# Evacuation of the output projection's PSUM tiles in the node stage, regrouped by bank, with the matching semaphore counts

A Trainium2 kernel in raw Bass, reviewed for correctness before it was run.

## The reference

~~~python
import numpy as np
import jax
import jax.numpy as jnp
def _softmax(x, axis=-1):
    return jax.nn.softmax(x, axis=axis)
def _gelu(x):
    return jax.nn.gelu(x, approximate=True)
def _silu(x):
    return jax.nn.silu(x)
def _sigmoid(x):
    return jax.nn.sigmoid(x)
def _layernorm(x, axis=-1, eps=1e-05):
    m = jnp.mean(x, axis=axis, keepdims=True)
    v = jnp.var(x, axis=axis, keepdims=True)
    return (x - m) / jnp.sqrt(v + eps)
def _scatter_add(tgt, idx, src, axis=0):
    return tgt.at[idx].add(src)
def _segment_sum(src, seg, n):
    return jax.ops.segment_sum(src, seg, n)
kernel_name = 'mk_gnn_resnorm_d2_gnn_r8_fbbfc9'
def setup_inputs(seed: int=0):
    np.random.seed(seed)
    _w = jnp.asarray
    def _rec_inputs():
        import jax
        import jax.numpy as jnp
        _gk = jax.random.key(seed)
        x = -0.0003713 + 1 * jax.random.normal(jax.random.fold_in(_gk, 1), (12500, 256), jnp.float32)
        src = jax.random.randint(jax.random.fold_in(_gk, 2), (200000,), 0, 12500, jnp.int32)
        dst = jax.random.randint(jax.random.fold_in(_gk, 3), (200000,), 0, 12500, jnp.int32)
        _o = jnp.argsort(dst, stable=True)
        src = src[_o]
        dst = dst[_o]
        edge_attr_3 = 0.000669165 + 0.999965 * jax.random.normal(jax.random.fold_in(_gk, 11), (200000, 3), jnp.float32)
        edge_type_64 = jax.random.randint(jax.random.fold_in(_gk, 13), (200000,), 0, 64, jnp.int32)
        return (x, src, dst, edge_attr_3, edge_type_64)
    x, src, dst, edge_attr_3, edge_type_64 = _rec_inputs()
    def _L0_gnn_setup():
        import jax, jax.numpy as jnp
        import numpy as np
        N_NODES = 6250
        N_EDGES = 62500
        IN_DIM = 256
        HID = 64
        HEADS = 4
        N_REL = 64
        key = jax.random.key(seed)
        ks = jax.random.split(key, 16)
        s = 0.02
        return {'node_features': jax.random.normal(ks[0], (N_NODES, IN_DIM), jnp.float32), 'edge_index': jax.random.randint(ks[1], (2, N_EDGES), 0, N_NODES, jnp.int32), 'edge_relations': jax.random.randint(ks[2], (N_EDGES,), 0, N_REL, jnp.int32), 'query_emb': jax.random.normal(ks[3], (IN_DIM,), jnp.float32), 'Wq': jax.random.normal(ks[4], (IN_DIM, HID * HEADS), jnp.float32) * s, 'bq': jnp.zeros((HID * HEADS,), jnp.float32), 'Wk': jax.random.normal(ks[5], (IN_DIM, HID * HEADS), jnp.float32) * s, 'bk': jnp.zeros((HID * HEADS,), jnp.float32), 'Wv': jax.random.normal(ks[6], (IN_DIM, HID * HEADS), jnp.float32) * s, 'bv': jnp.zeros((HID * HEADS,), jnp.float32), 'rel_w': jax.random.normal(ks[7], (N_REL, HID), jnp.float32) * s, 'Wo': jax.random.normal(ks[8], (HID * HEADS, IN_DIM), jnp.float32) * s, 'bo': jnp.zeros((IN_DIM,), jnp.float32), 'gamma': jnp.ones((IN_DIM,), jnp.float32), 'beta': jnp.zeros((IN_DIM,), jnp.float32)}
    _L0_gnn_all = _L0_gnn_setup()
    _L0_gnn_in = {k: v for k, v in _L0_gnn_all.items() if k in ('query_emb', 'Wq', 'bq', 'Wk', 'bk', 'Wv', 'bv', 'rel_w', 'Wo', 'bo', 'gamma', 'beta')}
    del _L0_gnn_all
    def _L1_gnn_setup():
        import jax, jax.numpy as jnp
        import numpy as np
        N = 6250
        H = 256
        E = 100000
        F = 3
        DIST_SCALE = 4.0
        LN_EPS = 1e-05
        key = jax.random.key(seed)
        ks = jax.random.split(key, 8)
        x = jax.random.normal(ks[0], (N, H), dtype=jnp.float32)
        edge_index = jax.random.randint(ks[1], (2, E), 0, N, dtype=jnp.int64)
        edge_attr = jax.random.normal(ks[2], (E, F), dtype=jnp.float32)
        W1 = jax.random.normal(ks[3], (H, H), dtype=jnp.float32) * 0.02
        b1 = jnp.zeros((H,), dtype=jnp.float32)
        W2 = jax.random.normal(ks[4], (H, H), dtype=jnp.float32) * 0.02
        b2 = jnp.zeros((H,), dtype=jnp.float32)
        gamma = jnp.ones((H,), dtype=jnp.float32)
        beta = jnp.zeros((H,), dtype=jnp.float32)
        return {'x': x, 'edge_index': edge_index, 'edge_attr': edge_attr, 'W1': W1, 'b1': b1, 'W2': W2, 'b2': b2, 'gamma': gamma, 'beta': beta}
    _L1_gnn_all = _L1_gnn_setup()
    _L1_gnn_in = {k: v for k, v in _L1_gnn_all.items() if k in ('W1', 'b1', 'W2', 'b2', 'gamma', 'beta')}
    del _L1_gnn_all
    return {'x': x, 'src': src, 'dst': dst, 'edge_attr_3': edge_attr_3, 'edge_type_64': edge_type_64, 'L0_gnn_query_emb': _L0_gnn_in['query_emb'], 'L0_gnn_Wq': _L0_gnn_in['Wq'], 'L0_gnn_bq': _L0_gnn_in['bq'], 'L0_gnn_Wk': _L0_gnn_in['Wk'], 'L0_gnn_bk': _L0_gnn_in['bk'], 'L0_gnn_Wv': _L0_gnn_in['Wv'], 'L0_gnn_bv': _L0_gnn_in['bv'], 'L0_gnn_rel_w': _L0_gnn_in['rel_w'], 'L0_gnn_Wo': _L0_gnn_in['Wo'], 'L0_gnn_bo': _L0_gnn_in['bo'], 'L0_gnn_gamma': _L0_gnn_in['gamma'], 'L0_gnn_beta': _L0_gnn_in['beta'], 'L1_gnn_W1': _L1_gnn_in['W1'], 'L1_gnn_b1': _L1_gnn_in['b1'], 'L1_gnn_W2': _L1_gnn_in['W2'], 'L1_gnn_b2': _L1_gnn_in['b2'], 'L1_gnn_gamma': _L1_gnn_in['gamma'], 'L1_gnn_beta': _L1_gnn_in['beta']}
def reference(x, src, dst, edge_attr_3, edge_type_64, L0_gnn_query_emb, L0_gnn_Wq, L0_gnn_bq, L0_gnn_Wk, L0_gnn_bk, L0_gnn_Wv, L0_gnn_bv, L0_gnn_rel_w, L0_gnn_Wo, L0_gnn_bo, L0_gnn_gamma, L0_gnn_beta, L1_gnn_W1, L1_gnn_b1, L1_gnn_W2, L1_gnn_b2, L1_gnn_gamma, L1_gnn_beta):
    import jax
    import jax.numpy as jnp
    def _L0_gnn_ref(node_features, edge_index, edge_relations, query_emb, Wq, bq, Wk, bk, Wv, bv, rel_w, Wo, bo, gamma, beta):
        import jax, jax.numpy as jnp
        import numpy as np
        N_NODES = 6250
        N_EDGES = 62500
        IN_DIM = 256
        HID = 64
        HEADS = 4
        N_REL = 64
        N = node_features.shape[0]
        D = rel_w.shape[1]
        H = Wq.shape[1] // D
        enh = node_features + 0.1 * query_emb[None, :]
        Q = (enh @ Wq + bq).reshape(N, H, D)
        K = (enh @ Wk + bk).reshape(N, H, D)
        V = (enh @ Wv + bv).reshape(N, H, D)
        src, dst = (edge_index[0], edge_index[1])
        rel = rel_w[edge_relations]
        mod_k = K[src] + 0.2 * rel[:, None, :]
        scores = jnp.einsum('ehd,ehd->eh', Q[dst], mod_k) / D ** 0.5
        seg_max = jax.ops.segment_max(scores, dst, num_segments=N)
        ex = jnp.exp(scores - seg_max[dst])
        denom = jax.ops.segment_sum(ex, dst, num_segments=N)
        w = ex / denom[dst]
        agg = jax.ops.segment_sum(w[:, :, None] * V[src], dst, num_segments=N)
        deg = jax.ops.segment_sum(jnp.ones((src.shape[0],), jnp.float32), dst, num_segments=N)
        msgs = jnp.where(deg[:, None, None] > 0, agg, V)
        out = msgs.reshape(N, H * D) @ Wo + bo
        x = out + node_features
        mu = jnp.mean(x, axis=-1, keepdims=True)
        var = jnp.var(x, axis=-1, keepdims=True)
        return (x - mu) / jnp.sqrt(var + 1e-05) * gamma + beta
    def _L1_gnn_ref(x, edge_index, edge_attr, W1, b1, W2, b2, gamma, beta):
        import jax, jax.numpy as jnp
        import numpy as np
        N = 6250
        H = 256
        E = 100000
        F = 3
        DIST_SCALE = 4.0
        LN_EPS = 1e-05
        src = edge_index[0]
        dst = edge_index[1]
        n_nodes = x.shape[0]
        feat = edge_attr.astype(jnp.float32)
        feat_norm = jnp.sqrt(jnp.sum(feat * feat, axis=1) + 1e-12)
        w = jnp.exp(-DIST_SCALE * feat_norm).astype(x.dtype)
        w = jnp.maximum(w, 0.0)
        weighted = x[src] * w[:, None]
        agg = jax.ops.segment_sum(weighted, dst, num_segments=n_nodes)
        wsum = jax.ops.segment_sum(w, dst, num_segments=n_nodes)
        agg = agg / jnp.maximum(wsum, 1e-06)[:, None]
        h = jax.nn.gelu(jnp.dot(agg, W1.T) + b1, approximate=False)
        msg = jnp.dot(h, W2.T) + b2
        y = x + msg
        mu = jnp.mean(y, axis=-1, keepdims=True)
        var = jnp.mean(jnp.square(y - mu), axis=-1, keepdims=True)
        return (y - mu) * jax.lax.rsqrt(var + LN_EPS) * gamma + beta
    edge_index = jnp.stack([src, dst])
    x = _layernorm(x + _L0_gnn_ref(x, edge_index, edge_type_64, L0_gnn_query_emb, L0_gnn_Wq, L0_gnn_bq, L0_gnn_Wk, L0_gnn_bk, L0_gnn_Wv, L0_gnn_bv, L0_gnn_rel_w, L0_gnn_Wo, L0_gnn_bo, L0_gnn_gamma, L0_gnn_beta), axis=-1)
    x = _layernorm(x + _L1_gnn_ref(x, edge_index, edge_attr_3, L1_gnn_W1, L1_gnn_b1, L1_gnn_W2, L1_gnn_b2, L1_gnn_gamma, L1_gnn_beta), axis=-1)
    return x
_drawn_inputs = setup_inputs
def setup_inputs(seed=0):
    import zlib
    import numpy as np
    out = dict(_drawn_inputs(seed))
    spreads = {'L0_gnn_bq': (0.0, 0.8),
     'L0_gnn_bk': (0.0, 2.0),
     'L0_gnn_bv': (0.0, 0.509),
     'L0_gnn_bo': (0.0, 0.1),
     'L0_gnn_gamma': (1.0, 0.2),
     'L0_gnn_beta': (0.0, 0.1),
     'L1_gnn_b1': (0.0, 0.8),
     'L1_gnn_b2': (0.0, 0.1),
     'L1_gnn_gamma': (1.0, 0.2),
     'L1_gnn_beta': (0.0, 0.1)}
    factors = {'edge_attr_3': 4.128,
     'L0_gnn_query_emb': 8.0,
     'L0_gnn_Wq': 8.0,
     'L0_gnn_Wk': 8.0,
     'L0_gnn_Wv': 3.999,
     'L0_gnn_rel_w': 47.702,
     'L0_gnn_Wo': 2.698,
     'L1_gnn_W1': 3.635,
     'L1_gnn_W2': 3.223}
    for name, (base, spread) in spreads.items():
        noise = np.random.default_rng([zlib.crc32(name.encode()), seed]).standard_normal(out[name].shape)
        drawn = base * np.exp(spread * noise) if base else spread * noise
        out[name] = jnp.asarray(drawn.astype(out[name].dtype))
    for name, factor in factors.items():
        out[name] = (out[name] * factor).astype(out[name].dtype)
    return out
~~~

## The kernel before

This version failed with a data race:

~~~text
PsumBankConflict: PSUM bank conflict (core 0): DVE READ(ps_o_n0) and the earlier PE WRITE(ps_o_n0) both use PSUM bank 4, partitions 0-31, and nothing orders them: the earlier instruction is PE instruction #5778 and engine DVE is only synchronized with PE instructions through #5775. Two engines may not access one 2048-byte PSUM bank within the same 32-partition quadrant at the same time, reads included and whether or not their bytes overlap (here partitions 0-127 on PE and 0-127 on DVE): the bank is one single-ported RAM per partition and the hardware does not arbitrate. On trn2 the NEFF runs to completion and NRT reports TRAINIUM_NC_ERROR_TYPE_PSUM_COLLISION (NRT_EXEC_COMPLETED_WITH_ERR, code 1004), a colliding read can return corrupted data and a colliding Activation or DVE write is mostly dropped; measured for every pairing of a PE write, an Activation read or write and a DVE read or write in one block, clean across quadrants and across banks. Order the two with a semaphore wait, or put them on different banks. (neuron-cc's scheduler fences such pairs, in a pass concourse does not run; Tile serializes the accesses to each PSUM bank.)
Prior Instruction I-3649 :  PE Matmult out=[dt.float32@ps_o_n0_set+256:[[2048, 128], [1, 256]]] in=[dt.float32@wa_n0_set+256:[[512, 128], [1, 256]], dt.float32@scores_set+4608:[[6656, 128], [1, 128]]] start_tensor_calc=False stop_tensor_calc=True tile_size=(128, 128) tile_position=(0, 0)  update:S[out_done_n0]++1
[cut]
~~~

Parts that the change does not touch are left out, as marked.

~~~python
from contextlib import ExitStack
import concourse.bass as bass
from concourse import mybir
F32 = mybir.dt.float32
BF16 = mybir.dt.bfloat16
I32 = mybir.dt.int32
ALU = mybir.AluOpType
ACT = mybir.ActivationFunctionType
AX = mybir.AxisListType
ENGINE = mybir.EngineType
P = 128
N = 12500
E = 200000
D = 256
HEADS = 4
HD = D // HEADS
REL = 64
FC = D // P
NODE_TILES = -(-N // P)
NPAD = NODE_TILES * P
LAST_ROWS = N - (NODE_TILES - 1) * P
EDGE_TILES = -(-E // P)
GROUPS = -(-(EDGE_TILES + NODE_TILES - 1) // P)
STEPS = GROUPS * P
SLOTS = GROUPS * P
FULL_ROWS = E // SLOTS
TAIL = E - FULL_ROWS * SLOTS
FIELDS = 4
BODY = 16
HALF = BODY // 2
ITERS = STEPS // BODY
BATCH = 7
BATCHES = NODE_TILES // BATCH
PAIRS = BATCHES // 2
ACCW = D + HEADS
PAD_DST = 30000.0
NEG = -1.0e30
EPS = 1e-5
SCALE = HD ** -0.5
# ... lines 40 to 48 left out
def gnn_kernel(nc, x, src, dst, edge_attr, edge_type, query, wq, bq, wk, bk, wv, bv, rel_w, wo, bo, gamma0, beta0,
               w1, b1, w2, b2, gamma1, beta1, out):
    top = ExitStack()
    def sem(name):
        return top.enter_context(nc.semaphore(name))
    def tile(ctx, name, shape, dt=F32):
        return ctx.enter_context(nc.sbuf_tensor(name, shape, dt))
    def bank(ctx, name, shape, dt=F32):
        return ctx.enter_context(nc.psum_tensor(name, shape, dt))
# ... lines 58 to 74 left out
    rec_d = nc.dram_tensor("edge_records", [STEPS, FIELDS * P], F32).ap()
    match_d = nc.dram_tensor("match_rows", [STEPS, 2 * P], BF16).ap()
    k_d = nc.dram_tensor("k_rows", [NPAD, D], F32).ap()
    v_d = nc.dram_tensor("v_rows", [NPAD, D], F32).ap()
    x1_d = nc.dram_tensor("x1_rows", [NPAD, D], F32).ap()
    with top:
# ... lines 81 to 108 left out
        with ExitStack() as ctx:
# ... lines 110 to 144 left out
            with nc.Block() as block:
# ... lines 146 to 188 left out
                def _(v):
# ... lines 190 to 242 left out
                    ch.after(nc.vector.tensor_tensor(tile_f[:], jt[:, :, 1], step_q[:], ALU.add))
                    nc.vector.tensor_scalar(tile_i[:], tile_f[:], 0.0, float(STEPS - 1), ALU.max, ALU.min).then_inc(cnt_ready, 1)
                    for c in range(4):
                        w = STEPS // 4
                        nc.vector.tensor_scalar(step_node[0:1, c * w:(c + 1) * w], ps_row[0:1, c, 0:w],
                                                float(NODE_TILES - 1), None, ALU.min)
                    dve_total[0] = ch.n
                @block.tensor
# ... lines 251 to 577 left out
        with ExitStack() as ctx:
# ... lines 579 to 592 left out
            by_group = scores[:].rearrange("p (q g) h -> p g h q", g=GROUPS)
            units = [(h, g0, min(4, GROUPS - g0)) for h in range(HEADS) for g0 in range(0, GROUPS, 4)]
            per_head = len(units) // HEADS
            with nc.Block() as block:
# ... lines 597 to 698 left out
                    def _(v):
                        nc.vector.memset(ring[:, :, D:D + 1], 1.0).then_inc(ones_set, 1)
                        nc.vector.memset(acc_flat, 0.0).then_inc(cleared, 1)
                        v.wait_ge(cleared, 1)
                        def match(it, g):
                            for u in range(4 * g, 4 * g + 4):
                                s = it * BODY + u
                                if layer == 0:
                                    nc.vector.tensor_scalar(onehot[:, u % 8], col_id[:], dst_rel[:, bass.DynSlice(s, 1)], None,
                                                            ALU.is_equal).then_inc(onehot_ready, 1)
                                else:
                                    nc.vector.tensor_scalar(onehot[:, u % 8], col_id[:], dst_rel[:, bass.DynSlice(s, 1)],
                                                            dist_w[:, bass.DynSlice(s, 1)], ALU.is_equal, ALU.mult).then_inc(onehot_ready, 1)
                            if layer == 0:
                                w = scores[:, bass.DynSlice(it * BODY + 4 * g, 4), :]
                                half = (g % 2) * 4
                                for u in range(4 * g, 4 * g + 4):
                                    v.wait_ge(gathered[u], base + it * 16 + 16)
                                nc.vector.tensor_copy(weighed[:, half:half + 4, D:ACCW], w).then_inc(w_copied, 1)
                                nc.vector.tensor_tensor(
                                    weighed[:, half:half + 4, 0:D].rearrange("p s (h d) -> p s h d", d=HD),
                                    ring[:, 4 * g:4 * g + 4, 0:D].rearrange("p s (h d) -> p s h d", d=HD),
                                    w.unsqueeze(3).to_broadcast([P, 4, HEADS, HD]), ALU.mult).then_inc(weighed_ready, 1)
                        def add(n, u, node, first=False):
                            v.wait_ge(summed, n + 1)
                            if not first:
                                v.wait_ge(added, n)
                            part = node_acc[:, bass.DynSlice(node, 1), 0:wide]
                            nc.vector.tensor_tensor(part, part, ps_sum[:, u % 8, 0:wide].unsqueeze(1), ALU.add).then_inc(added, 1)
                        match(0, 0)
                        for g in range(1, 4):
                            match(0, g)
                            nodes = load_nodes(ENGINE.DVE, 4 * (g - 1), 4)
                            for k in range(4):
                                u = 4 * (g - 1) + k
                                add(u, u, nodes[k], first=u == 0)
                        with v.Fori(1, ITERS) as it:
                            for g in range(4):
                                match(it, g)
                                if g % 2 == 0:
                                    nodes = load_nodes(ENGINE.DVE, it * BODY + 4 * g - 4, 8)
                                for k in range(4):
                                    u = 4 * (g - 1) + k
                                    add(it * BODY + u, u % BODY, nodes[(g % 2) * 4 + k])
                        nodes = load_nodes(ENGINE.DVE, STEPS - 4, 4)
                        for k in range(4):
                            add(STEPS - 4 + k, BODY - 4 + k, nodes[k])
                    @block.tensor
                    def _(pe):
                        if layer == 1:
                            pe.wait_ge(ones_set, 1)
                        def sums(it, first=False):
                            for u in range(BODY):
                                n = it * BODY + u
                                pe.wait_ge(onehot_ready, n + 1)
                                if layer == 0 and u % 4 == 0:
                                    pe.wait_ge(w_copied, it * 4 + u // 4 + 1)
                                    pe.wait_ge(weighed_ready, it * 4 + u // 4 + 1)
                                if layer == 1:
                                    pe.wait_ge(gathered[u], base + it * 16 + 16)
                                if not (first and u < 8):
                                    pe.wait_ge(added, n - 7)
                                edge_rows = weighed[:, u % 8, :] if layer == 0 else ring[:, u, :]
                                nc.tensor.matmul(ps_sum[:, u % 8, 0:wide], onehot[:, u % 8], edge_rows, start=True, stop=True).then_inc(summed, 1)
                        sums(0, first=True)
                        with pe.Fori(1, ITERS) as it:
                            sums(it)
        def node_stage(layer):
            tag = f"_n{layer}"
            in_d, out_d = (x, x1_d) if layer == 0 else (x1_d, out)
            gamma, beta = (gamma0, beta0) if layer == 0 else (gamma1, beta1)
            with ExitStack() as ctx:
                xin = carve(scores_flat, [P, 2, BATCH, D], start=0)
                spare = carve(ring_flat, [P, 2, BATCH, D], start=0)
                msg_t = carve(scores_flat, [P, FC, BATCH * P], start=2 * BATCH * D)
                msg = tile(ctx, "msg" + tag, [P, 2, BATCH, D])
                hid_t = tile(ctx, "hid_t" + tag, [P, FC, BATCH * P]) if layer else None
                wa = carve(dst_rel[:], [P, FC, D], start=0) if layer else tile(ctx, "wa" + tag, [P, FC, D])
                wb = carve(dst_rel[:], [P, FC, D]) if layer else None
                raw = carve(same_prev[:], [P, 2, FC, D], start=0) if layer else None
                gamma_b = tile(ctx, "gamma_b" + tag, [P, D])
                beta_b = tile(ctx, "beta_b" + tag, [P, D])
                bias_row = tile(ctx, "bias_row" + tag, [1, D])
                b1_col = tile(ctx, "b1_col" + tag, [P, FC])
                inv = same_next[:, 0:NODE_TILES * HEADS].rearrange("p (j h) -> p j h", h=HEADS)
                lone = same_next[:, NODE_TILES * HEADS:2 * NODE_TILES * HEADS].rearrange("p (j h) -> p j h", h=HEADS)
                stat = tile(ctx, "stat" + tag, [P, BATCH, 6])
                mom = tile(ctx, "mom" + tag, [P, BATCH, 2])
                rstd = tile(ctx, "rstd" + tag, [P, BATCH, 4])
                ps_x = bank(ctx, "ps_x" + tag, [P, 2, 512])
                ps_h = bank(ctx, "ps_h" + tag, [P, 2, 512])
                ps_o = bank(ctx, "ps_o" + tag, [P, 4, 512])
                S = {k: sem(k + tag) for k in (
                    "w_landed", "w_turned", "w_ready", "stored0", "stored1", "in_landed0", "in_landed1", "v_landed0", "v_landed1",
                    "msg_ready", "msg_turned", "msg_t_ready", "hid_done", "hid_ready", "out_done", "res_ready",
                    "var_ready", "std_ready", "scale_ready", "normed", "beta_added", "v_masked", "c_v", "padded", "inv_ready")}
                def batch_rows(dram, b, full=BATCH):
                    return dram[bass.DynSlice(b * (BATCH * P), full * P), :].rearrange("(t p) d -> p t d", p=P)
                with nc.Block() as block:
                    @block.sync
                    def _(sp):
                        if layer == 0:
                            sp.dma_start(wa[:], wo.rearrange("(c p) n -> p c n", p=P)).then_inc(S["w_landed"], 16)
                        else:
                            sp.dma_start(raw[:, 0], w1.rearrange("(c p) n -> p c n", p=P)).then_inc(S["w_landed"], 16)
                            sp.dma_start(raw[:, 1], w2.rearrange("(c p) n -> p c n", p=P)).then_inc(S["w_landed"], 16)
                            for c in range(FC):
                                sp.dma_start(b1_col[:, c:c + 1], b1[c * P:(c + 1) * P].rearrange("(p a) -> p a", a=1)).then_inc(S["w_landed"], 16)
                        sp.dma_start(bias_row[:], row(b2 if layer else bo)).then_inc(S["w_landed"], 16)
                        sp.dma_start(gamma_b[:], gamma.partition_broadcast(P)).then_inc(S["w_landed"], 16)
                        sp.dma_start(beta_b[:], beta.partition_broadcast(P)).then_inc(S["w_landed"], 16)
                        def load(it, h, last=False):
                            b = it * 2 + h
                            full = BATCH - 1 if last and layer == 0 else BATCH
                            if layer == 0:
                                sp.dma_start(spare[:, h], batch_rows(v_d, b)).then_inc(S[f"v_landed{h}"], 16)
                            if last and layer == 0:
                                sp.wait_ge(S["padded"], 1)
                                sp.dma_start(xin[0:LAST_ROWS, h, full, :], in_d[(NODE_TILES - 1) * P:N, :]).then_inc(S[f"in_landed{h}"], 16)
                            sp.dma_start(xin[:, h, 0:full], batch_rows(in_d, b, full)).then_inc(S[f"in_landed{h}"], 16)
                        def store(it, h, last=False):
                            b = it * 2 + h
                            sp.wait_ge(S["normed"], (b + 1) * 2 * BATCH)
                            full = BATCH - 1 if last and layer == 1 else BATCH
                            sp.dma_start(batch_rows(out_d, b, full), xin[:, h, 0:full]).then_inc(S[f"stored{h}"], 16)
                            if last and layer == 1:
                                sp.dma_start(out_d[(NODE_TILES - 1) * P:N, :], xin[0:LAST_ROWS, h, full, :]).then_inc(S[f"stored{h}"], 16)
                        load(0, 0)
                        load(0, 1)
                        with sp.Fori(0, PAIRS - 2) as it:
                            for h in range(2):
                                store(it, h)
                                sp.wait_ge(S[f"stored{h}"], it * 16 + 16)
                                load(it + 1, h)
                        for h in range(2):
                            store(PAIRS - 2, h)
                            sp.wait_ge(S[f"stored{h}"], (PAIRS - 1) * 16)
                            load(PAIRS - 1, h, last=h == 1)
                        store(PAIRS - 1, 0)
                        store(PAIRS - 1, 1, last=True)
                        sp.wait_ge(S["stored0"], PAIRS * 16)
                        sp.wait_ge(S["stored1"], PAIRS * 16 + (16 if layer == 1 else 0))
                    @block.gpsimd
                    def _(pool):
                        pool.wait_ge(S["w_landed"], (4 if layer == 0 else 7) * 16)
                        if layer == 0:
                            pool.wait_ge(S["inv_ready"], 1)
                        def side(it, h, last=False):
                            b = it * 2 + h
                            if layer == 0:
                                pool.wait_ge(S[f"v_landed{h}"], it * 16 + 16)
                                nc.gpsimd.tensor_tensor(
                                    spare[:, h].rearrange("p t (h d) -> p (t h) d", d=HD), spare[:, h].rearrange("p t (h d) -> p (t h) d", d=HD),
                                    lone[:, bass.DynSlice(b * BATCH, BATCH), :].rearrange("p t h -> p (t h)").unsqueeze(2).to_broadcast([P, BATCH * HEADS, HD]),
                                    ALU.mult).then_inc(S["v_masked"], 1)
                                pool.wait_ge(S["msg_ready"], b + 1)
                            pool.wait_ge(S[f"in_landed{h}"], it * 16 + (32 if last and layer == 0 else 16))
                            nc.gpsimd.tensor_tensor(spare[:, h], xin[:, h], beta_b[:].unsqueeze(1).to_broadcast([P, BATCH, D]),
                                                    ALU.add).then_inc(S["beta_added"], 1)
                        with pool.Fori(0, PAIRS - 1) as it:
                            side(it, 0)
                            side(it, 1)
                        side(PAIRS - 1, 0)
                        side(PAIRS - 1, 1, last=True)
                    @block.tensor
                    def _(pe):
                        pe.wait_ge(S["w_landed"], (4 if layer == 0 else 7) * 16)
                        if layer == 1:
                            for k in range(2):
                                for c in range(FC):
                                    for i in range(FC):
                                        last = nc.tensor.transpose(ps_h[:, k, (i * FC + c) * P:(i * FC + c + 1) * P], raw[:, k, c, i * P:(i + 1) * P], ident[:])
                            last.then_inc(S["w_turned"], 1)
                            pe.wait_ge(S["w_ready"], 2)
                        def batch(b, par, first=False):
                            pe.wait_ge(S["msg_ready"], b + 1)
                            for t in range(BATCH):
                                n = b * BATCH + t
                                slot = (par * BATCH + t) % 2
                                if not (first and t < 2):
                                    pe.wait_ge(S["msg_t_ready"], n - 1)
                                for c in range(FC):
                                    last = nc.tensor.transpose(ps_x[:, slot, c * P:(c + 1) * P], msg[:, par, t, c * P:(c + 1) * P], ident[:])
                                last.then_inc(S["msg_turned"], 1)
                            rows_t = msg_t
                            pe.wait_ge(S["msg_t_ready"], (b + 1) * BATCH)
                            if layer == 1:
                                k = 0
                                for lo, hi in ((0, 4 * P), (4 * P, BATCH * P)):
                                    for o in range(FC):
                                        if not (first and k < 2):
                                            pe.wait_ge(S["hid_ready"], b * 4 + k - 1)
                                        for c in range(FC):
                                            last = nc.tensor.matmul(ps_h[:, k % 2, 0:hi - lo], wa[:, c, o * P:(o + 1) * P], msg_t[:, c, lo:hi],
                                                                    start=c == 0, stop=c == FC - 1)
                                        last.then_inc(S["hid_done"], 1)
                                        k += 1
                                rows_t = hid_t
                                pe.wait_ge(S["hid_ready"], b * 4 + 4)
                            if not first:
                                pe.wait_ge(S["res_ready"], b * BATCH)
                            w = wb if layer else wa
                            for t in range(BATCH):
                                o = ps_o[:, t // 2, (t % 2) * D:(t % 2 + 1) * D]
                                nc.tensor.matmul(o, ones_row[0:1, :], bias_row[0:1, :], start=True, stop=False)
                                for c in range(FC):
                                    last = nc.tensor.matmul(o, rows_t[:, c, t * P:(t + 1) * P], w[:, c, :], start=False, stop=c == FC - 1)
                                last.then_inc(S["out_done"], 1)
                        batch(0, 0, first=True)
                        batch(1, 1)
                        with pe.Fori(1, PAIRS) as it:
                            batch(it * 2, 0)
                            batch(it * 2 + 1, 1)
                    @block.scalar
                    def _(act):
                        if layer == 1:
                            act.wait_ge(S["w_landed"], 7 * 16)
                            act.wait_ge(S["w_turned"], 1)
                            for k, w in enumerate((wa, wb)):
                                nc.scalar.activation(w[:].rearrange("p c n -> p (c n)"), ps_h[:, k, :], ACT.Copy).then_inc(S["w_ready"], 1)
                        def front(b, par, first=False):
                            for t in range(BATCH):
                                n = b * BATCH + t
                                act.wait_ge(S["msg_turned"], n + 1)
                                if t == 0 and not first:
                                    act.wait_ge(*((S["hid_done"], b * 4) if layer else (S["out_done"], b * BATCH)))
                                nc.scalar.activation(msg_t[:, :, t * P:(t + 1) * P], ps_x[:, (par * BATCH + t) % 2, 0:FC * P].rearrange("p (c n) -> p c n", n=P),
                                                     ACT.Copy).then_inc(S["msg_t_ready"], 1)
                            if layer == 1:
                                if not first:
                                    act.wait_ge(S["out_done"], b * BATCH)
                                k = 0
                                for lo, hi in ((0, 4 * P), (4 * P, BATCH * P)):
                                    for o in range(FC):
                                        act.wait_ge(S["hid_done"], b * 4 + k + 1)
                                        nc.scalar.activation(hid_t[:, o, lo:hi], ps_h[:, k % 2, 0:hi - lo], ACT.Gelu, bias=b1_col[:, o:o + 1]).then_inc(S["hid_ready"], 1)
                                        k += 1
                        def norms(b, par):
                            for r in range(2):
                                act.wait_ge(S["var_ready"], b * 2 + r + 1)
                                nc.scalar.activation(rstd[:, :, 1], rstd[:, :, 0], ACT.Sqrt).then_inc(S["std_ready"], 1)
                                act.wait_ge(S["scale_ready"], b * 2 + r + 1)
                                for t in range(BATCH):
                                    dest = xin[:, par, t] if r else msg[:, par, t]
                                    nc.scalar.activation(dest, msg[:, par, t], ACT.Identity, bias=rstd[:, t, 3:4], scale=rstd[:, t, 2:3]).then_inc(S["normed"], 1)
                        front(0, 0, first=True)
                        front(1, 1)
                        with act.Fori(0, PAIRS - 1) as it:
                            norms(it * 2, 0)
                            front(it * 2 + 2, 0)
                            norms(it * 2 + 1, 1)
                            front(it * 2 + 3, 1)
                        norms(2 * PAIRS - 2, 0)
                        norms(2 * PAIRS - 1, 1)
                    @block.vector
                    def _(v):
                        if layer == 0:
                            den = node_acc[:, :, D:ACCW]
                            nc.vector.tensor_scalar(lone, den, 0.0, None, ALU.is_le).then_inc(S["c_v"], 1)
                            v.wait_ge(S["c_v"], 1)
                            nc.vector.tensor_tensor(inv, den, lone, ALU.add).then_inc(S["c_v"], 1)
                            v.wait_ge(S["c_v"], 2)
                            nc.vector.reciprocal(inv, inv).then_inc(S["inv_ready"], 1)
                            v.wait_ge(S["inv_ready"], 1)
                        else:
                            nc.vector.tensor_scalar(inv[:, :, 0], node_acc[:, :, D], 1e-6, None, ALU.max).then_inc(S["c_v"], 1)
                            v.wait_ge(S["c_v"], 1)
                            nc.vector.reciprocal(inv[:, :, 0], inv[:, :, 0]).then_inc(S["inv_ready"], 1)
                            v.wait_ge(S["inv_ready"], 1)
                        v.wait_ge(S["w_landed"], (4 if layer == 0 else 7) * 16)
                        steps_v = 8
                        base_v = 2 if layer == 0 else 1
                        def front(b, par, first=False):
                            if not first:
                                v.wait_ge(S["normed"], b * (2 * BATCH) - 2 * BATCH)
                            sums = node_acc[:, bass.DynSlice(b * BATCH, BATCH), 0:D]
                            if layer == 0:
                                nc.vector.tensor_tensor(
                                    msg[:, par].rearrange("p t (h d) -> p t h d", d=HD), sums.rearrange("p t (h d) -> p t h d", d=HD),
                                    inv[:, bass.DynSlice(b * BATCH, BATCH), :].unsqueeze(3).to_broadcast([P, BATCH, HEADS, HD]),
                                    ALU.mult).then_inc(S["inv_ready"], 1)
                                v.wait_ge(S["inv_ready"], b + 2)
                                v.wait_ge(S["v_masked"], b + 1)
                                nc.vector.tensor_tensor(msg[:, par], msg[:, par], spare[:, par], ALU.add).then_inc(S["msg_ready"], 1)
                            else:
                                nc.vector.tensor_tensor(msg[:, par], sums, inv[:, bass.DynSlice(b * BATCH, BATCH), 0:1].to_broadcast([P, BATCH, D]),
                                                        ALU.mult).then_inc(S["msg_ready"], 1)
                        def tail(b, par):
                            cv = b * steps_v + base_v
                            v.wait_ge(S["beta_added"], b + 1)
                            for t in range(BATCH):
                                v.wait_ge(S["out_done"], b * BATCH + t + 1)
                                nc.vector.tensor_tensor(msg[:, par, t], ps_o[:, t // 2, (t % 2) * D:(t % 2 + 1) * D], xin[:, par, t],
                                                        ALU.add).then_inc(S["res_ready"], 1)
                            for r in range(2):
                                if r == 1:
                                    v.wait_ge(S["normed"], b * (2 * BATCH) + BATCH)
                                    nc.vector.tensor_tensor(msg[:, par], msg[:, par], gamma_b[:].unsqueeze(1).to_broadcast([P, BATCH, D]),
                                                            ALU.mult).then_inc(S["c_v"], 1)
                                    v.wait_ge(S["c_v"], cv + 3 + 1)
                                    nc.vector.tensor_tensor(msg[:, par], msg[:, par], spare[:, par], ALU.add).then_inc(S["c_v"], 1)
                                    v.wait_ge(S["c_v"], cv + 3 + 2)
                                else:
                                    v.wait_ge(S["res_ready"], b * BATCH + BATCH)
                                k = cv + (5 if r else 0)
                                for t in range(BATCH):
                                    op = nc.vector.bn_stats(stat[:, t], msg[:, par, t])
                                op.then_inc(S["c_v"], 1)
                                v.wait_ge(S["c_v"], k + 1)
                                for t in range(BATCH):
                                    op = nc.vector.bn_aggr(mom[:, t], stat[:, t])
                                op.then_inc(S["c_v"], 1)
                                v.wait_ge(S["c_v"], k + 2)
                                nc.vector.tensor_scalar(rstd[:, :, 0], mom[:, :, 1], EPS, None, ALU.add).then_inc(S["var_ready"], 1)
                                v.wait_ge(S["std_ready"], b * 2 + r + 1)
                                nc.vector.reciprocal(rstd[:, :, 2], rstd[:, :, 1]).then_inc(S["c_v"], 1)
                                v.wait_ge(S["c_v"], k + 3)
                                nc.vector.scalar_tensor_tensor(out=rstd[:, :, 3], in0=mom[:, :, 0], scalar=-1.0, in1=rstd[:, :, 2],
                                                               op0=ALU.mult, op1=ALU.mult).then_inc(S["scale_ready"], 1)
                        front(0, 0, first=True)
                        front(1, 1, first=True)
                        with v.Fori(0, PAIRS - 1) as it:
                            tail(it * 2, 0)
                            front(it * 2 + 2, 0)
                            tail(it * 2 + 1, 1)
                            front(it * 2 + 3, 1)
                        if layer == 0:
                            v.wait_ge(S["stored1"], (PAIRS - 1) * 16)
                            nc.vector.memset(xin[:, 1, BATCH - 1], 0.0).then_inc(S["padded"], 1)
                        tail(2 * PAIRS - 2, 0)
                        v.wait_ge(S["normed"], (2 * PAIRS - 1) * 2 * BATCH)
                        tail(2 * PAIRS - 1, 1)
        summing(0)
        node_stage(0)
        summing(1)
        node_stage(1)
    return nc
_INS = ['x', 'src', 'dst', 'edge_attr_3', 'edge_type_64', 'L0_gnn_query_emb', 'L0_gnn_Wq', 'L0_gnn_bq', 'L0_gnn_Wk',
        'L0_gnn_bk', 'L0_gnn_Wv', 'L0_gnn_bv', 'L0_gnn_rel_w', 'L0_gnn_Wo', 'L0_gnn_bo', 'L0_gnn_gamma', 'L0_gnn_beta',
        'L1_gnn_W1', 'L1_gnn_b1', 'L1_gnn_W2', 'L1_gnn_b2', 'L1_gnn_gamma', 'L1_gnn_beta']
_OUTS = [((N, D), 'float32')]
def kernel(**inputs):
    import numpy as _np
    import concourse.bacc as _bacc
    from concourse import mybir as _mybir
    from concourse.bass_utils import run_bass_kernel_spmd as _run
    nc = _bacc.Bacc("TRN2", target_bir_lowering=False, num_devices=1)
    arrays, args = {}, []
    for name in _INS:
        a = _np.ascontiguousarray(inputs[name])
        arrays[f"in_{name}_dram"] = a
        args.append(nc.dram_tensor(f"in_{name}_dram", a.shape, _mybir.dt.from_np(a.dtype), kind="ExternalInput").ap())
    for i, (shape, dtype) in enumerate(_OUTS):
        dt = _mybir.dt.from_np(_np.dtype(dtype))
        args.append(nc.dram_tensor(f"out_{i}_dram", shape, dt, kind="ExternalOutput").ap())
    gnn_kernel(nc, *args)
    r = _run(nc, [arrays], core_ids=[0])
    return r.results[0]["out_0_dram"]
~~~

## The change

The node stage packs two 256-column output tiles into each 2 KiB bank of `ps_o`, so Vector must not read a bank while TensorE is still filling its other half. The change makes Vector's residual add work on a whole bank: it waits for both tiles of the pair, then adds up to 512 columns in one instruction. The seventh tile of a batch stands alone in the fourth bank. `res_ready` now rises four times per batch, and the two waits on it are rescaled to match.

~~~diff
--- before.py
+++ after.py
@@ -895,9 +895,9 @@
                                         k += 1
                                 rows_t = hid_t
                                 pe.wait_ge(S["hid_ready"], b * 4 + 4)
                             if not first:
-                                pe.wait_ge(S["res_ready"], b * BATCH)
+                                pe.wait_ge(S["res_ready"], b * 4)
                             w = wb if layer else wa
                             for t in range(BATCH):
                                 o = ps_o[:, t // 2, (t % 2) * D:(t % 2 + 1) * D]
                                 nc.tensor.matmul(o, ones_row[0:1, :], bias_row[0:1, :], start=True, stop=False)
@@ -985,12 +985,13 @@
                                                         ALU.mult).then_inc(S["msg_ready"], 1)
                         def tail(b, par):
                             cv = b * steps_v + base_v
                             v.wait_ge(S["beta_added"], b + 1)
-                            for t in range(BATCH):
-                                v.wait_ge(S["out_done"], b * BATCH + t + 1)
-                                nc.vector.tensor_tensor(msg[:, par, t], ps_o[:, t // 2, (t % 2) * D:(t % 2 + 1) * D], xin[:, par, t],
-                                                        ALU.add).then_inc(S["res_ready"], 1)
+                            for t in range(0, BATCH, 2):
+                                n = min(2, BATCH - t)
+                                v.wait_ge(S["out_done"], b * BATCH + t + n)
+                                nc.vector.tensor_tensor(msg[:, par, t:t + n], ps_o[:, t // 2, 0:n * D].rearrange("p (t d) -> p t d", d=D),
+                                                        xin[:, par, t:t + n], ALU.add).then_inc(S["res_ready"], 1)
                             for r in range(2):
                                 if r == 1:
                                     v.wait_ge(S["normed"], b * (2 * BATCH) + BATCH)
                                     nc.vector.tensor_tensor(msg[:, par], msg[:, par], gamma_b[:].unsqueeze(1).to_broadcast([P, BATCH, D]),
@@ -998,9 +999,9 @@
                                     v.wait_ge(S["c_v"], cv + 3 + 1)
                                     nc.vector.tensor_tensor(msg[:, par], msg[:, par], spare[:, par], ALU.add).then_inc(S["c_v"], 1)
                                     v.wait_ge(S["c_v"], cv + 3 + 2)
                                 else:
-                                    v.wait_ge(S["res_ready"], b * BATCH + BATCH)
+                                    v.wait_ge(S["res_ready"], b * 4 + 4)
                                 k = cv + (5 if r else 0)
                                 for t in range(BATCH):
                                     op = nc.vector.bn_stats(stat[:, t], msg[:, par, t])
                                 op.then_inc(S["c_v"], 1)
~~~

## The check

The check is the build for the chip, then a run in the instruction-level simulator with its race detector on. The run must end, and the outputs must be finite and agree with the reference within bounds. The ways it can end:

A. it passes
B. a data race: two accesses to the same memory (SBUF, PSUM or DRAM) that nothing orders, a PSUM bank conflict among them
C. a semaphore race: a wait that different increments can meet, or an increment or clear that is not ordered with a wait and can change what the wait sees
D. deadlock or hang: instructions wait on each other for ever, whether the build finds the cycle, the simulator stops, or the run times out
E. NaN or inf turns up in an output or on the way
F. wrong values: finite, but they differ from the reference by more than the check allows
G. a read of memory that was never written or still holds another tile's data, or an access out of bounds
H. the build refuses the kernel: no space, an operand or instruction that the hardware rules do not allow, or a check of the builder such as low-precision accumulation
I. the chip stops the program with an error

## The review, before the run

**Banks of `ps_o`, the changed place.** Tile t goes to bank `t // 2`, so the banks hold tiles (0,1), (2,3), (4,5) and (6).
- Vector waits `out_done >= b * BATCH + t + n`, which is 7b+2, 7b+4, 7b+6 and 7b+7. `out_done` rises once per tile, on its last matmul, so each wait covers the last PE write of that bank in the batch.
- PE may then be writing the next bank, which is allowed. The PSUM page of the Trainium skill forbids two engines only on the same bank and quadrant.
- PE returns to bank 0 in batch b+1 after `res_ready >= b * 4` evaluated there, so all four reads of the batch before are done.

**Counts.** `range(0, BATCH, 2)` gives t = 0, 2, 4, 6, hence four increments per batch over 14 batches. Both waits, `b * 4` on PE and `b * 4 + 4` before `bn_stats`, use four. No other line of the node stage waits on `res_ready`.

**Shapes.** `ps_o[:, t // 2, 0:n * D]` rearranged is [128, n, 256], equal to `msg[:, par, t:t + n]` and `xin[:, par, t:t + n]`. At t = 6, n is 1. The read stays inside one bank and takes one PSUM input.

**Accumulation.** The second tile's `start=True` clears the bank's written bits but not its data. The first tile's group is already closed, so its sum survives.

**Deadlock.** PE batch 1 waits for the four adds of `tail(0)`. Those need `out_done` 7 and `beta_added` 1, and neither depends on batch 1. PE batch 2 transposes before it waits `res_ready >= 8`, so ACT's `front(2)` is fed. `tail(1)` follows `front(2)` on Vector, and `front(2)` needs `normed >= 14` and, in layer 0, also `v_masked >= 3`, whose reload of `spare` follows a store that waits for the same `normed >= 14`. No cycle appears.

**Later code, which the earlier failure may have hidden.**
- `ps_x`: tile n waits `msg_t_ready >= n - 1`, so tile n-2 of the same slot has been read. Slot parity carries across batches.
- `ps_h`: chunk k waits `hid_ready >= b * 4 + k - 1`, the previous user of its bank. The weight transposes are fenced by `w_turned` and `w_ready`.
- `msg_t` and `hid_t`: ACT waits `out_done` or `hid_done` of the batch before it overwrites them.
- `msg`: Vector's `front(b)` waits `normed >= 14b - 14`, so `norms(b-2)` is over. PE's transposes precede `out_done`.
- `rstd` and `mom`: `front` between tails waits for `normed`, and before the last tail an explicit `normed` wait stands in. `c_v` rises eight times per batch, as `steps_v` says.
- `spare`: masked, read by Vector, then refilled after `msg_ready`. Its reload follows the store, which waits `normed >= 14(b + 1)`.
- `xin`: ACT overwrites it only after `scale_ready`, behind the residual add and `beta_added`.
- Last batch of layer 0: `in_landed1` reaches 96 + 32 = 128 and the wait is 6·16 + 32 = 128. The memset waits `stored1 >= 96`, and the DMA waits `padded`.
- `summing(1)`: the one-hot slot u % 8 is reused only after `add` has waited for the matmul eight steps back. PE waits `added >= n - 7` on the bank.

**Numerics.** The sum is the same fp32 add in a wider instruction. W1 is transposed into the right lhsT layout and W2 into the right rhs layout, and both norms use `EPS`.

**Least trust.** The parts left out deserve it: the layer 1 gather, the lifetime of `dist_w` across `node_stage(0)`, and `carve(dst_rel[:], [P, FC, D])` without `start`, which must not alias `wa`. The explicit `start=0` elsewhere suggests the default is not zero. Layer 1 may not have run in this form before.

Chances: A 0.74, B 0.09, C 0.03, D 0.03, E 0.02, F 0.05, G 0.02, H 0.01, I 0.01.

Forecast: A

## The result

The version passed the check.

## Why

**What the earlier run decides.** The matmul in the report, #5778, writes `ps_o_n0_set+256` with `stop_tensor_calc=True`. Its `msg_t` operand starts at 4608 = 3584 + 896 + 128, which is chunk c = 1 of tile t = 1. Tile 1 is the right half of the first bank of `ps_o`. The loop issues three matmuls per tile, so #5775 closes tile 0, and Vector was synchronised only that far. Vector was therefore reading tile 0 while PE could still fill the other half of the bank.

**Read after write on a bank.** Vector now waits with `v.wait_ge(S["out_done"], b * BATCH + t + n)`, that is 7b+2, 7b+4, 7b+6 and 7b+7. Each value is reached by the last matmul of the last tile in that bank. PE moves on to the next bank, so reading and filling can still overlap, but on different banks. Waiting for `t + 1` while reading the pair would leave the same conflict unordered (not run).

**Write after read on a bank.** In batch b PE waits with `pe.wait_ge(S["res_ready"], b * 4)`. Adds at t = 0, 2, 4, 6 give four increments per batch, so all four banks of the previous batch have been read by then.

**The two rescaled waits.** Each would hang if it had kept the old factor (not run).
- With `b * BATCH` on PE, batch 1 would need 7. `tail(0)` gives 4, and `tail(1)` cannot start its adds before batch 1's matmuls.
- With `b * BATCH + BATCH` on Vector, `tail(0)` would wait for 7 from its own four adds.

**The odd tile.** `n = min(2, BATCH - t)` is 1 at t = 6. With a fixed 2, Vector would wait for `out_done` 7b+8 (not run). That is tile 0 of the next batch, which PE holds back until the fourth add of this batch. The slice of `msg` would also ask for an eighth tile.

**Numbers.** `ps_o[:, t // 2, 0:n * D].rearrange("p (t d) -> p t d", d=D)` puts tile t first and tile t+1 second, matching `(t % 2) * D` on the writing side. The three operands are [128, n, 256] and the add is still fp32. The second tile's `start=True` clears the bank's written bits and leaves the data outside its own columns, as the Trainium skill's page "PSUM — Partial Sum Buffer" states. The first tile has finished accumulating by then, so its sum stays.

**Neighbouring buffers.** `msg`, `xin` and `spare` keep their old fences: `normed`, `beta_added`, `msg_ready` and `stored`. The one wait on `res_ready` on Vector, before the first round of `bn_stats`, now asks for `b * 4 + 4`, so all seven tiles of `msg` are written before the statistics.

**What the evidence leaves open.** The pass covers the whole program but does not isolate any one fence. The earlier report names one pair in layer 0, so it does not show how the rest of the old version would have fared. The lines left out are supported only by the pass itself. No timing is shown.

## On a chip

The pass shows ordering and numbers in the simulator; no chip run is shown. On a chip, Gelu and Sqrt come from piecewise-cubic tables generated to an error budget, as the Trainium skill's page "ScalarE: Activation LUTs" states, and nothing shown says how closely the simulator follows them. The bank order itself rests on increments attached to the matmuls and adds in the code.

## The review in hindsight

The forecast of A was right. The step that decided it was writing the four `out_done` thresholds, "7b+2, 7b+4, 7b+6 and 7b+7", next to the bank of each tile, then counting four `res_ready` increments against both waits. That closed the race in both directions and ruled out a hang from a stale factor.

The review went on to code that the earlier stop may have hidden, with numbers where they mattered: `in_landed1` at 128, eight `c_v` steps per batch, `normed >= 14`. The pass agrees with those readings.

One useful piece of evidence went unused. The tool message gives the offset 256 and the gap from #5775 to #5778, which identify the fault as the other half of the same bank. Reading that first would have shown that the change answers the reported pair exactly, rather than leaving it to be inferred from the rule. The doubt over `carve(dst_rel[:], [P, FC, D])` was fair, since the helper is left out; the pass shows no harm from it.

## What to carry to other kernels

When tiles of two matmul groups share a PSUM bank and its quadrants, check that the reader waits for the last group in that bank that is not itself held back until the read, and that the bank's next writer waits for the reader, because a conflict needs no overlapping bytes. When one instruction replaces several, recount its semaphore and rescale every wait on it, on every engine, the instruction's own included. Check the remainder separately: an odd last tile needs its own wait value and its own width.
